# Decoder layer: retention, cross-attention and gated feed-forward with layer norms

A Trainium2 kernel in Tile, and a series of changes to it. Each change is traced through the code, then its result is given.

The kernel runs one decoder layer on 8 × 100 tokens of width 1024, held with features on partitions and tokens in two halves of 400 columns. Most matrix operands are split into a high and a low float32r part, and `mm3` adds three TensorE products into a PSUM bank; the eight banks carry the tags `a` (3), `s` (4) and `v` (1). Weights stream by DMA through three `wst` slots and four `w` slots, with ScalarE and VectorE doing most of the splits, and intermediate results travel through DRAM tiles such as `o1d`, `qd`, `zd2` and `hd`. In the first and last phases `seven` forms 2 × 2 block products from seven multiplications, and `in_turn` interleaves such units as generators. Order comes from the tracked reads and writes of each tile and from the release of its slot, while SBUF pools open and close on a left and a right stack.

## The inputs

The reference program's inputs, by name, type and shape:

~~~text
x: float32 [8, 100, 1024]
ctx_2048: float32 [8, 722, 1024]
L0_attn_Wq: float32 [1024, 1024]
L0_attn_Wk: float32 [1024, 1024]
L0_attn_Wv: float32 [1024, 2048]
L0_attn_Wg: float32 [1024, 2048]
L0_attn_Wo: float32 [2048, 1024]
L0_attn_g_norm_weight: float32 [256]
L0_xattn_wq: float32 [1024, 2048]
L0_xattn_wk: float32 [1024, 512]
L0_xattn_wv: float32 [1024, 512]
L0_xattn_wo: float32 [2048, 1024]
L0_xattn_wk_ctx: float32 [1024, 512]
L0_xattn_wv_ctx: float32 [1024, 512]
L0_xattn_q_norm_w: float32 [128]
L0_xattn_k_norm_w: float32 [128]
L0_ffn_w_gate: float32 [4096, 1024]
L0_ffn_w_up: float32 [4096, 1024]
L0_ffn_w_down: float32 [1024, 4096]
~~~

## The kernel

This version passes the check below.

~~~python
import math
import concourse.bass as bass
import concourse.tile as tile
from concourse import bass_isa, mybir
from concourse.masks import make_identity
from concourse._compat import with_exitstack
F32 = mybir.dt.float32
FR = mybir.dt.float32r
AF = mybir.ActivationFunctionType
ALU = mybir.AluOpType
PSUM = bass.MemoryType.PSUM
DRAM = bass.MemoryType.DRAM
RED = bass_isa.ReduceOp
P = 128
B, T, D = 8, 100, 1024
NB = 4
N = NB * T
KT = D // P
QT = KT // 2
SC, SH = 722, 362
SN = [SH, SC - SH]
NC = 7
ORDER = (6, 5, 0, 1, 2, 3, 4)
C5 = SC - 5 * P
R6 = SC + T - 6 * P
T6 = T - R6
N6 = 4 * R6
NH1 = 8
NKV = 4
NHID = 32
UNITS = NHID // 2
NEG = -1.0e30
LN_EXP = "natural_log_exp_and_others"
@with_exitstack
def decoder_layer(ctx, tc, xT, cT, w1, wo1, w2, wo2, wc, w3, wd, gw, qw, kw, trig, dec, mask, out):
    nc = tc.nc
    def sbuf(name, bufs, side=None):
        return tc.tile_pool(name=name, bufs=bufs, side=side, reuse_waits="tile")
    cp = ctx.enter_context(sbuf("const", 1))
    wp = ctx.enter_context(sbuf("wp", 1))
    dr = ctx.enter_context(tc.tile_pool(name="dr", bufs=1, space=DRAM))
    ps = ctx.enter_context(tc.tile_pool(name="ps", bufs=1, space=PSUM))
    banks = {"a": 3, "s": 4, "v": 1}
    def bank(tag):
        return ps.tile([P, 512], F32, tag=tag, name=tag, bufs=banks[tag])
    def f32(ap):
        return ap.bitcast(F32)
    def bt(ap):
        return ap.rearrange("p (b t) -> p b t", b=NB)
    def split(dst, src):
        split2(dst[:, 0], dst[:, 1], src)
    def split2(hi, lo, src):
        nc.scalar.copy(hi, src)
        nc.vector.tensor_tensor(lo, src, f32(hi), ALU.subtract)
    def load_w(src, w=None, parts=1):
        st = wp.tile([P, KT * P], F32, tag="wst", name="wst", bufs=3)
        if w is None:
            w = wp.tile([P, 2, KT * P], FR, tag="w", name="w", bufs=4)
        for i in range(parts):
            c = slice(i * KT * P // parts, (i + 1) * KT * P // parts)
            nc.sync.dma_start(out=st[:, c], in_=src[:, c])
            split(w[:, :, c], st[:, c])
        return w
    def load_ws(i):
        w = wp.tile([P, 2, KT * P], FR, tag="w", name="w", bufs=4)
        nc.sync.dma_start(out=f32(w), in_=f32(wcd[i]))
        return w
    def mm3(acc, lh, ll, rh, rl, start, stop, chain=False):
        nc.tensor.matmul(acc, lh, rh, start=start, stop=False, skip_group_check=chain)
        nc.tensor.matmul(acc, lh, rl, start=False, stop=False, skip_group_check=chain)
        nc.tensor.matmul(acc, ll, rh, start=False, stop=stop, skip_group_check=chain)
    def mmw(acc, w, k, rh, rl, start, stop):
        c = slice(k * P, (k + 1) * P)
        mm3(acc, w[:, 0, c], w[:, 1, c], rh, rl, start, stop)
    turn = [0]
    def acc_tag():
        turn[0] += 1
        return "as"[turn[0] % 2]
    def proj(w, z, n=N, tag="a"):
        acc = bank(tag)[:, :n]
        for k in range(KT):
            t = z[k // QT]
            mmw(acc, w, k, t[:, 0, k % QT, :n], t[:, 1, k % QT, :n], k == 0, k == KT - 1)
        return acc
    def ln_exp():
        tc.keep_in_program_order(nc.scalar.preload_act_table_set(LN_EXP))
    def inv_root(pool, ss, eps, n=N, pin=False):
        r = pool.tile([P, n], F32, tag="r0", name="r0")
        ln = nc.scalar.activation(r, ss, AF.Ln, bias=eps)
        if pin:
            tc.keep_in_program_order(ln)
        nc.scalar.activation(r, r, AF.Exp, scale=-0.5)
        q = pool.tile([P, n], F32, tag="r1", name="r1")
        nc.scalar.activation(q, r, AF.Square)
        nc.vector.scalar_tensor_tensor(q, ss, eps, q, ALU.add, ALU.mult)
        nc.vector.scalar_tensor_tensor(q, q, 3.0, r, ALU.subtract, ALU.mult)
        return q
    def all_red(pool, x, tag, op=RED.add):
        y = pool.tile([P, N], F32, tag=tag, name=tag)
        nc.gpsimd.partition_all_reduce(y, x, P, op)
        return y
    def rope(pool, acc, cosw, sinw, tag="t1", op=ALU.add):
        t1 = pool.tile([P, N], F32, tag=tag, name=tag)
        t2 = pool.tile([P, N], F32, tag="t2", name="t2")
        h = P // 2
        nc.scalar.copy(t2[0:h], acc[h:P])
        nc.scalar.copy(t2[h:P], acc[0:h])
        nc.vector.tensor_tensor(bt(t1), bt(acc), cosw[:, None, :].to_broadcast([P, NB, T]), ALU.mult)
        nc.vector.tensor_tensor(bt(t2), bt(t2), sinw[:, None, :].to_broadcast([P, NB, T]), ALU.mult)
        nc.vector.tensor_tensor(t1, t1, t2, op)
        return t1
    def tokens_first(pool, acc, copied=True):
        vt = acc
        if copied:
            vt = pool.tile([P, N], F32, tag="vt", name="vt", bufs=1)
            nc.scalar.copy(vt, acc)
        tr = bank("s")
        for b in range(NB):
            nc.tensor.transpose(tr[0:T, b * P:(b + 1) * P], vt[:, b * T:(b + 1) * T], ident)
        return tr[0:T]
    o1d = dr.tile([NH1, P, 2, 2, 2, N], FR, name="o1d")
    qd = dr.tile([NKV, 4, P, B, 2, T], FR, name="qd")
    kd = dr.tile([NKV, P, B, 2, T], FR, name="kd")
    vd = dr.tile([NKV, T, B, 2, P], FR, name="vd")
    o2d = dr.tile([B, P, NKV, 4, 2, T], FR, name="o2d")
    zd = dr.tile([2, P, KT, N], F32, name="zd")
    zd2 = dr.tile([2, P, KT, N], F32, name="zd2")
    wcd = dr.tile([2 * NKV, P, 2, KT * P], FR, name="wcd")
    hd = dr.tile([QT - 1, 7, P, 2, QT, N], FR, name="hd")
    h3d = dr.tile([4, P, 2, QT, N], FR, name="h3d")
    bp = ctx.enter_context(sbuf("big", 2 * KT // QT))
    def big(shape):
        return bp.tile(shape, FR, tag="big", name="big")
    ident = cp.tile([P, P], F32, name="ident")
    make_identity(nc, ident)
    onem = cp.tile([P, P], F32, name="onem")
    nc.vector.memset(onem, 1.0 / D)
    onem7 = cp.tile([P, P], F32, name="onem7")
    nc.vector.memset(onem7, 1.0 / (D - P))
    def const(v, name):
        t = cp.tile([P, 1], F32, name=name)
        nc.vector.memset(t, v)
        return t
    eps_ln = const(1e-5, "eps_ln")
    eps_o = const(256e-5, "eps_o")
    eps_k = const(128e-6, "eps_k")
    rks = []
    for i in range(2):
        rk = cp.tile([P, 6], F32, name=f"rk{i}")
        nc.vector.memset(rk, 1.0)
        rks.append(rk)
    msk = cp.tile([P, 2, T], F32, name="msk")
    wts = cp.tile([P, 4], F32, name="wts")
    gws = cp.tile([P, 2], F32, name="gws")
    kws = cp.tile([P, 1], F32, name="kws")
    tq = cp.tile([P, 2, T], F32, name="tq")
    tk = cp.tile([P, 2, T], F32, name="tk")
    def load_constants(p, trg):
        dcy = p.tile([T, NH1, T], F32, name="dcy", bufs=1)
        nc.sync.dma_start(out=dcy, in_=dec)
        nc.sync.dma_start(out=msk, in_=mask)
        nc.sync.dma_start(out=wts[:, 0:2], in_=gw)
        nc.sync.dma_start(out=wts[:, 2:3], in_=qw)
        nc.sync.dma_start(out=wts[:, 3:4], in_=kw)
        nc.vector.tensor_scalar(gws, wts[:, 0:2], -8.0, None, ALU.mult)
        nc.vector.tensor_scalar(kws, wts[:, 3:4], -0.5 * math.sqrt(P), None, ALU.mult)
        nc.vector.tensor_scalar(tq, trg[:, 2:4], wts[:, 2:3], None, ALU.mult)
        nc.vector.tensor_scalar(tk, trg[:, 2:4], wts[:, 3:4], None, ALU.mult)
        for t in (tq, tk):
            sw = p.tile([P, T], F32, tag="vt", name="sw", bufs=1)
            nc.vector.tensor_copy(sw, t[:, 1])
            nc.vector.tensor_copy(t[0:P // 2, 1], sw[P // 2:P])
            nc.vector.tensor_copy(t[P // 2:P, 1], sw[0:P // 2])
        return dcy
    def out_proj(half, w, load_o, res, yp, ybufs, p, make_z, dst, after=None):
        og = load_o(half)
        y = yp.tile([P, KT, N], F32, tag="y", name="y", bufs=ybufs)
        s1 = p.tile([P, N], F32, tag="s1", name="s1", bufs=2)
        first = 4 if half == 0 else 1
        for ms in [range(first)] + [[m] for m in range(first, KT)]:
            if half == 1 and KT - 1 in ms:
                early = norm_early(y, s1, p)
            accs = [bank(("aaasaaaa", "sssaaass")[half][m])[:, :N] for m in ms]
            for c in range(2):
                for m, acc in zip(ms, accs):
                    wt = load_w(w[m, c])
                    for k in range(KT):
                        kt = c * KT + k
                        rh, rl = og(kt)
                        a = acc if len(rh.shape) == 2 else bt(acc)
                        mmw(a, wt, k, rh, rl, kt == 0, kt == 2 * KT - 1)
            for m, acc in zip(ms, accs):
                rs = yp.tile([P, N], F32, tag="rs", name="rs", bufs=2)
                nc.sync.dma_start(out=rs, in_=res[half, :, m])
                if half == 1 and m == KT - 1:
                    nc.vector.tensor_tensor(rs, rs, early[0], ALU.subtract)
                nc.vector.tensor_tensor(y[:, m], acc, rs, ALU.add)
                if half == 0 or m < KT - 1:
                    add_up(s1, y, m)
        z = make_z(half)
        if half == 0:
            scaled(y, norm_root(y, s1, p), lambda m: dst[half, :, m], z)
        else:
            norm_late(y, early, p, lambda m: dst[half, :, m], z)
        if after is not None:
            after(half, y)
        return z
    def add_up(s1, y, m):
        if m > 0:
            nc.vector.tensor_tensor(s1, y[:, 0] if m == 1 else s1, y[:, m], ALU.add)
    def squares(y, p, ms):
        s2 = None
        for m in ms:
            sq = p.tile([P, y.shape[2]], F32, tag="sq", name="sq", bufs=2)
            nc.scalar.activation(sq, y[:, m], AF.Square)
            if s2 is None:
                s2 = sq
            else:
                s3 = p.tile([P, y.shape[2]], F32, tag="s2", name="s2", bufs=2)
                nc.vector.tensor_tensor(s3, s2, sq, ALU.add)
                s2 = s3
        return s2
    def scaled(y, r, dst, z=None):
        for m in range(KT):
            nc.vector.scalar_tensor_tensor(y[:, m], y[:, m], -0.5, r, ALU.mult, ALU.mult)
            if z is not None:
                split(z[m // QT][:, :, m % QT], y[:, m])
            nc.sync.dma_start(out=dst(m), in_=y[:, m])
    def norm_root(y, s1, p, idle_pe=False):
        n = y.shape[2]
        mean = bank("s")[:, :n]
        nc.tensor.matmul(mean, onem, s1, start=True, stop=True)
        for m in range(KT):
            nc.vector.tensor_tensor(y[:, m], y[:, m], mean, ALU.subtract)
        var = bank("v")[:, :n]
        for m in range(KT) if idle_pe else [KT]:
            ms = [m] if idle_pe else range(KT)
            nc.tensor.matmul(var, onem, squares(y, p, ms), start=m == 0 or not idle_pe, stop=m >= KT - 1)
        vs = p.tile([P, n], F32, tag="vs", name="vs")
        nc.scalar.copy(vs, var)
        return inv_root(p, vs, eps_ln, n)
    def norm_early(y, s1, p):
        n = y.shape[2]
        mean = bank("s")[:, :n]
        nc.tensor.matmul(mean, onem7, s1, start=True, stop=True)
        for m in range(KT - 1):
            nc.vector.tensor_tensor(y[:, m], y[:, m], mean, ALU.subtract)
        var = bank("v")[:, :n]
        nc.tensor.matmul(var, onem, squares(y, p, range(KT - 1)), start=True, stop=False)
        return mean, var
    def norm_late(y, early, p, dst, z):
        n = y.shape[2]
        delta = bank("s")[:, :n]
        nc.tensor.matmul(delta, onem, y[:, KT - 1], start=True, stop=True)
        nc.tensor.matmul(early[1], onem, squares(y, p, [KT - 1]), start=False, stop=True)
        vs = p.tile([P, n], F32, tag="vs", name="vs")
        nc.scalar.activation(vs, delta, AF.Square)
        nc.vector.tensor_tensor(vs, early[1], vs, ALU.subtract)
        r = inv_root(p, vs, eps_ln, n)
        for m in range(KT):
            nc.vector.tensor_tensor(y[:, m], y[:, m], delta, ALU.subtract)
        scaled(y, r, dst, z)
    H = QT * P
    def load_raw(src):
        st = wp.tile([P, KT * P], F32, tag="wst", name="wst", bufs=3)
        if isinstance(src, list):
            for i, s in enumerate(src):
                nc.sync.dma_start(out=st[:, i * H:(i + 1) * H].rearrange("p (u c) -> p u c", u=QT), in_=s)
        else:
            nc.sync.dma_start(out=st, in_=src)
        return st
    def w_split(src):
        w = wp.tile([P, 2, KT * P], FR, tag="w", name="w", bufs=4)
        split(w, src)
        return w
    def seven(pool, src0, src1, zb, tags, temp=None, got=None, into=None):
        r0, r1 = load_raw(src0), load_raw(src1)
        a11, a12, a21, a22 = r0[:, :H], r0[:, H:], r1[:, :H], r1[:, H:]
        x, y, z = (bank(t)[:, :N] for t in tags)
        def prod(acc, wt, b, start=True, stop=True):
            t, c = wt
            for k in range(QT):
                e = slice(c * H + k * P, c * H + (k + 1) * P)
                mm3(acc, t[:, 0, e], t[:, 1, e], zb[b][:, 0, k], zb[b][:, 1, k],
                    start and k == 0, stop and k == QT - 1, True)
        def first(acc, name):
            with tc.high_priority():
                if into is not None:
                    nc.vector.tensor_tensor(into[name], acc, into[name], ALU.add)
                    return None
                t = temp()
                nc.scalar.copy(t, acc)
            return t
        def rest(t, acc, name):
            with tc.high_priority():
                t = t if into is None else into[name]
                nc.vector.tensor_tensor(t, acc, t, ALU.add)
            if got is not None:
                got(name, t)
        ta = w_split(r0)
        v = pool.tile([P, 2 * H], F32, tag="ws", name="ws", bufs=1)
        nc.vector.tensor_tensor(v[:, :H], a21, a22, ALU.add)
        nc.vector.tensor_tensor(a21, a11, a21, ALU.subtract)
        nc.vector.tensor_tensor(a11, v[:, :H], a11, ALU.subtract)
        nc.vector.tensor_tensor(v[:, H:], a12, a11, ALU.subtract)
        yield
        prod(x, (ta, 0), "b11")
        p1 = first(x, "c11")
        td = pool.tile([P, 2, H], FR, tag="wd", name="wd", bufs=1)
        split(td, a11)
        yield
        prod(z, (ta, 1), "b21")
        rest(p1, z, "c11")
        tb = w_split(r1)
        yield
        prod(x, (td, 0), "t2", start=False)
        u2 = first(x, "c21")
        yield
        prod(y, (tb, 0), "t3")
        p7 = first(y, "c22")
        tv = w_split(v)
        yield
        prod(x, (tv, 0), "t1", start=False)
        rest(p7, x, "c22")
        yield
        prod(y, (tb, 1), "t4", start=False)
        rest(u2, y, "c21")
        yield
        prod(x, (tv, 1), "b22", start=False)
        if into is not None:
            rest(None, x, "c12")
        else:
            got("c12", x)
    def in_turn(units):
        at = sorted((7 * i + 2 * j, i) for i in range(len(units)) for j in range(-1, 7))
        started = {}
        for _, i in at:
            make, then = units[i]
            if i not in started:
                started[i] = make()
            try:
                next(started[i])
            except StopIteration:
                then()
    with sbuf("l1", 2) as p:
        def temp():
            return p.tile([P, N], F32, tag="tp", name="tp", bufs=10)
        zb = {}
        for half in range(2):
            for j in (1, 2):
                zb["b%d%d" % (j, half + 1)] = big([P, 2, QT, N])
            if half == 0:
                w0 = load_w(w1[0, 0], parts=4)
            for k in range(KT):
                xs = temp()
                nc.sync.dma_start(out=xs, in_=xT[half, :, k])
                split(zb["b%d%d" % (k // QT + 1, half + 1)][:, :, k % QT], xs)
            if half == 0:
                wk0 = load_w(w1[0, 1])
                trg = p.tile([P, 4, T], F32, name="trg", bufs=1)
                nc.sync.dma_start(out=trg, in_=trig)
        x = [[zb["b11"], zb["b21"]], [zb["b12"], zb["b22"]]]
        dcy = load_constants(p, trg)
        def mixed(k):
            if k == 0:
                for name in ("t1", "t2", "t3"):
                    zb[name] = p.tile([P, 2, QT, N], FR, tag="zt", name=name, bufs=3)
            r = {}
            for name, half, kk in (("b11", 0, k), ("b12", 1, k), ("b21", 0, QT + k), ("b22", 1, QT + k)):
                r[name] = temp()
                nc.sync.dma_start(out=r[name], in_=xT[half, :, kk])
            r["t3"] = temp()
            for name, dst, a, b in (("t3", "t3", "b22", "b12"), ("t1", "b12", "b12", "b11"),
                                    ("t2", "b22", "b22", "b12"), ("t4", "b21", "b21", "b22")):
                nc.vector.tensor_tensor(r[dst], r[a], r[b], ALU.subtract)
                if name == "t4":
                    r4.append(r[dst])
                else:
                    split(zb[name][:, :, k], r[dst])
        r4 = []
        HB = ((0, 0), (1, 1), (0, 1), (1, 0))
        qk, v, oo, ss = {}, {}, {}, {}
        def of_qk(half, i, acc):
            qk[half, i] = rope(p, acc, trg[:, 2 * i], trg[:, 2 * i + 1], f"qk{i}", ALU.subtract)
        def of_v(half, blk, acc, copied):
            tr = tokens_first(p, acc, copied)
            v[half, blk] = p.tile([T, NB * P], F32, tag=f"v{blk}", name="vv")
            nc.scalar.copy(v[half, blk], tr)
        def core(h):
            for half in range(2):
                q, k = qk[half, 0], qk[half, 1]
                pf = p.tile([T, NB, T], F32, tag="pf", name="pf")
                s = bt(bank("v")[0:T, :N])
                for b in range(NB):
                    e = slice(b * T, (b + 1) * T)
                    nc.tensor.matmul(s[:, b], k[:, e], q[:, e], start=True, stop=True)
                nc.vector.tensor_tensor(pf, s, dcy[:, h, None, :].to_broadcast([T, NB, T]), ALU.mult)
                ot = p.tile([P, 2, N], F32, tag="ot", name="ot")
                sq = p.tile([P, 2, N], F32, tag="sq", name="sq", bufs=1)
                for blk in range(2):
                    vv = v[half, blk]
                    o = bank("s")[:, :N]
                    for b in range(NB):
                        nc.tensor.matmul(bt(o)[:, b], vv[:, b * P:(b + 1) * P], pf[:, b], start=True, stop=True)
                    nc.scalar.activation(ot[:, blk], o, AF.Copy, scale=gws[:, blk:blk + 1])
                    nc.scalar.activation(sq[:, blk], o, AF.Square)
                nc.vector.tensor_tensor(sq[:, 0], sq[:, 0], sq[:, 1], ALU.add)
                oo[half], ss[half] = ot, all_red(p, sq[:, 0], "ss")
            w = wp.tile([P, 2, KT * P], FR, tag="w", name="w", bufs=4)
            st = load_raw(wc[h])
            nc.scalar.copy(w[:, 0], st)
            nc.scalar.activation(w[:, 1], f32(w[:, 0]), AF.Copy, scale=-1.0)
            nc.sync.dma_start(out=f32(wcd[h]), in_=f32(w))
            nc.gpsimd.dma_start(out=f32(wcd[h])[:, 1], in_=st, accum_op=ALU.add)
        def gated(h, g):
            ln_exp()
            rs = [inv_root(p, ss[half], eps_o, pin=True) for half in range(2)]
            for half, r in enumerate(rs):
                t = oo[half]
                nc.vector.tensor_tensor(t, t, r[:, None, :].to_broadcast([P, 2, N]), ALU.mult)
                for blk in range(2):
                    nc.vector.tensor_tensor(t[:, blk], t[:, blk], g[half, blk], ALU.mult)
                of = p.tile([P, 2, N], FR, tag="of", name="of", bufs=1)
                split2(of, t, t)
                nc.sync.dma_start(out=f32(o1d[h, :, half, :, 0]), in_=f32(of))
                nc.sync.dma_start(out=f32(o1d[h, :, half, :, 1]), in_=t)
        def silu(acc, t=None):
            t = temp() if t is None else t
            nc.scalar.activation(t, acc, AF.Silu)
            return t
        for i in range(2):
            for half in range(2):
                of_qk(half, i, proj((w0, wk0)[i], x[half]))
            mixed(i)
        for blk in range(2):
            w = load_w(w1[0, 2 + blk])
            for half in range(2):
                of_v(half, blk, proj(w, x[half]), True)
            mixed(2 + blk)
        core(0)
        wg = [load_w(w1[0, 4 + blk]) for blk in range(2)]
        gated(0, {(half, blk): silu(proj(wg[blk], x[half])) for half in range(2) for blk in range(2)})
        zb["t4"] = big([P, 2, QT, N])
        for k in range(QT):
            split(zb["t4"][:, :, k], r4[k])
        C = ("c11", "c22", "c21", "c12")
        def unit(h, i, then):
            c = {}
            return (lambda: seven(p, w1[h, i], w1[h, i + 1], zb, "ass", temp, c.__setitem__),
                    lambda: then(h, [(hb, c[name]) for hb, name in zip(HB, C)]))
        def after_qk(h, c):
            for (half, i), acc in c:
                of_qk(half, i, acc)
        def after_v(h, c):
            for (half, blk), acc in c:
                of_v(half, blk, acc, (half, blk) == HB[3])
            core(h)
        def after_g(h, c):
            gated(h, {hb: silu(acc, None if hb == HB[3] else acc) for hb, acc in c})
        in_turn([unit(h, i, then) for h in range(1, NH1) for i, then in ((0, after_qk), (2, after_v), (4, after_g))])
    def load_o1(half):
        t = [big([P, 2, 2, 2, N]) for _ in range(4)]
        for h in range(NH1):
            nc.sync.dma_start(out=f32(t[h // 2][:, h % 2]), in_=f32(o1d[h, :, half]))
        return lambda k: (t[k // 4][:, k // 2 % 2, k % 2, 0], t[k // 4][:, k // 2 % 2, k % 2, 1])
    z1pool = sbuf("z1", 4)
    z1p = z1pool.__enter__()
    with sbuf("ln1", 1) as p:
        z1 = [out_proj(half, wo1, load_o1, xT, p, 2, p, lambda _: [z1p.tile([P, 2, QT, N], FR, tag="z", name="z")
                                                                 for _ in range(2)], zd) for half in range(2)]
    kapool = sbuf("ka", 2, "right")
    ka = kapool.__enter__()
    cz = []
    def load_context(b):
        cz.clear()
        for hf in range(2):
            n = SN[hf]
            z = [big([P, 2, QT, SH]) for _ in range(2)]
            for k in range(0, KT, 2):
                cs = wp.tile([P, KT * P], F32, tag="wst", name="cs", bufs=3)
                cs = cs[:, :2 * n].rearrange("p (k n) -> p k n", k=2)
                nc.sync.dma_start(out=cs, in_=cT[b, :, k:k + 2, hf * SH:hf * SH + n])
                split(z[k // QT][:, :, k % QT:k % QT + 2, :n], cs)
            cz.append(z)
    def context_keys(kv):
        kall = ka.tile([P, 2, SC + T], FR, tag="kall", name="kall")
        wk = load_ws(2 * kv)
        sq = ka.tile([P, SC], F32, tag="ksq", name="ksq", bufs=1)
        ss = ka.tile([P, 6 * P], F32, tag="kss", name="kss", bufs=1)
        row = dr.tile([6, P], F32, tag="row", name="row", bufs=2)
        nc.gpsimd.memset(ss[:, SC:], 1.0)
        def step(hf):
            n, at = SN[hf], slice(hf * SH, hf * SH + SN[hf])
            acc = proj(wk, cz[hf], n)
            nc.scalar.activation(sq[:, at], acc, AF.Square)
            nc.gpsimd.partition_all_reduce(ss[:, at], sq[:, at], P, RED.add)
            nc.scalar.activation(kall[:, 0, at], acc, AF.Copy, scale=kws)
            nc.vector.scalar_tensor_tensor(kall[:, 1, at], acc, kws, f32(kall[:, 0, at]), ALU.mult, ALU.subtract)
            if hf:
                nc.sync.dma_start(out=row.rearrange("c p -> (c p)")[None, :], in_=ss[0:1])
        return step, (kall, row)
    def context_values(kv):
        wv = load_ws(2 * kv + 1)
        vt = ka.tile([P, SC], F32, bufs=1, tag="cvt", name="cvt")
        for hf in range(2):
            copy = nc.scalar.copy if hf == 0 else nc.vector.tensor_copy
            copy(vt[:, hf * SH:hf * SH + SN[hf]], proj(wv, cz[hf], SN[hf]))
        return vt
    early = []
    with sbuf("l2", 2) as p:
        for kv in range(NKV):
            for i0, i1 in ((0, 4), (4, 6)) if kv == 0 else ((0, 2), (2, 4), (4, 6)):
                if (kv, i0) == (0, 4):
                    load_context(0)
                ws = [load_w(w2[kv, i]) for i in range(i0, i1)]
                if (kv, i0) in ((1, 2), (2, 2)):
                    step, kept = context_keys(kv - 1)
                    early.append(kept)
                if (kv, i0) in ((1, 2), (2, 0), (2, 2), (3, 0)):
                    step(i0 == 0)
                for half in range(2):
                    bs = slice(half * NB, (half + 1) * NB)
                    for i in range(i0, i1):
                        acc = proj(ws[i - i0], z1[half], tag=acc_tag())
                        if i == 5:
                            tr = tokens_first(p, acc).rearrange("p (b d) -> p b d", b=NB)
                            vs = p.tile([T, NB, 2, P], FR, tag="vs", name="vs", bufs=1)
                            split2(vs[:, :, 0], vs[:, :, 1], tr)
                            nc.sync.dma_start(out=f32(vd[kv, :, bs]), in_=f32(vs))
                            continue
                        sq = p.tile([P, N], F32, tag="sq", name="sq")
                        nc.scalar.activation(sq, acc, AF.Square)
                        ss = all_red(p, sq, "ss")
                        tb = tq if i < 4 else tk
                        t = rope(p, acc, tb[:, 0], tb[:, 1])
                        r = inv_root(p, ss, eps_k)
                        nc.vector.scalar_tensor_tensor(
                            t, t, -0.5 if i < 4 else -0.5 * math.sqrt(P), r, ALU.mult, ALU.mult)
                        d = p.tile([P, NB, 2, T], FR, tag="d", name="d", bufs=3)
                        split2(d[:, :, 0], d[:, :, 1], bt(t))
                        nc.sync.dma_start(out=f32(qd[kv, i, :, bs] if i < 4 else kd[kv, :, bs]), in_=f32(d))
    z1pool.__exit__(None, None, None)
    y2pool = sbuf("y2", 1)
    y2p = y2pool.__enter__()
    with sbuf("cx", 2) as p, sbuf("c1", 1) as p1:
        for b in range(B):
            if b > 0:
                load_context(b)
            for kv in range(NKV):
                if early:
                    kall, row = early.pop(0)
                else:
                    step, (kall, row) = context_keys(kv)
                    step(0)
                    step(1)
                nc.sync.dma_start(out=f32(kall[:, :, SC:]), in_=f32(kd[kv, :, b]))
                vall = p.tile([P, NC, 2, P], FR, tag="vall", name="vall")
                nc.sync.dma_start(out=f32(vall[C5:P, 5]), in_=f32(vd[kv, 0:P - C5, b]))
                nc.sync.dma_start(out=f32(vall[0:R6, 6]), in_=f32(vd[kv, P - C5:T, b]))
                q = p.tile([P, 4, 2, T], FR, tag="q", name="q")
                nc.sync.dma_start(out=f32(q).rearrange("p h l t -> p h (l t)"),
                                  in_=f32(qd[kv, :, :, b]).rearrange("h p l t -> p h (l t)"))
                vt = context_values(kv)
                for c0, c1, rows in ((0, 3, P), (3, 5, P), (5, 6, C5)):
                    tr = bank("s")
                    for c in range(c0, c1):
                        nc.tensor.transpose(tr[0:rows, (c - c0) * P:(c - c0 + 1) * P], vt[:, c * P:c * P + rows], ident)
                    src = tr[0:rows, 0:(c1 - c0) * P].rearrange("p (c d) -> p c d", d=P)
                    split2(vall[0:rows, c0:c1, 0], vall[0:rows, c0:c1, 1], src)
                rr = p.tile([P, 6], F32, tag="rr", name="rr")
                with nc.allow_non_contiguous_dma("a row turned into a column"):
                    nc.sync.dma_start(out=rr, in_=row.rearrange("c p -> p c"))
                r0 = p.tile([P, 6], F32, tag="rr0", name="rr0")
                nc.scalar.activation(r0, rr, AF.Ln, bias=eps_k)
                nc.scalar.activation(r0, r0, AF.Exp, scale=-0.5)
                r1 = p.tile([P, 6], F32, tag="rr1", name="rr1")
                nc.vector.tensor_tensor(r1, r0, r0, ALU.mult)
                nc.vector.scalar_tensor_tensor(r1, rr, eps_k, r1, ALU.add, ALU.mult)
                rk = rks[kv % 2]
                nc.vector.scalar_tensor_tensor(rk[:, 0:5], r1[:, 0:5], 3.0, r0[:, 0:5], ALU.subtract, ALU.mult)
                nc.vector.scalar_tensor_tensor(rk[0:C5, 5:6], r1[0:C5, 5:6], 3.0, r0[0:C5, 5:6], ALU.subtract, ALU.mult)
                s = p1.tile([P, NC, N], F32, tag="s", name="s")
                mx = p.tile([P, N], F32, tag="mx", name="mx")
                def part(ap, c):
                    ap = bt(ap)
                    return ap[0:R6, :, T6:] if c == 6 else ap
                for j, c in enumerate(ORDER):
                    rows, n, t0 = (R6, N6, T6) if c == 6 else (P, N, 0)
                    sp = bank("s")[0:rows, :n]
                    kh, kl = (kall[:, i, c * P:c * P + rows] for i in range(2))
                    mm3(bt(sp), kh, kl, q[:, :, 0, t0:], q[:, :, 1, t0:], True, True)
                    sc = s[0:rows, j, :n]
                    if c >= 5:
                        nc.vector.scalar_tensor_tensor(
                            bt(sc), bt(sp), rk[:, 5:6] if c == 5 else 1.0,
                            msk[0:rows, c - 5, None, t0:].to_broadcast([rows, 4, T - t0]), ALU.mult, ALU.add)
                    else:
                        nc.scalar.activation(sc, sp, AF.Copy, scale=rk[:, c:c + 1])
                        nc.vector.tensor_tensor(mx, s[:, 1] if j == 2 else mx, sc, ALU.max)
                    if j == 2:
                        m6 = part(mx, 6)
                        nc.vector.tensor_tensor(m6, m6, bt(s[0:R6, 0, :N6]), ALU.max)
                mb = all_red(p, mx, "mb", RED.max)
                ph = p1.tile([P, NC, N], FR, tag="ph", name="ph")
                pl = p1.tile([P, NC, N], FR, tag="pl", name="pl")
                sm = p.tile([P, N], F32, tag="mx", name="sm")
                for j0, j1 in ((0, 1), (1, 3), (3, 5), (5, 7)):
                    if j0 == 0:
                        e = s[0:R6, 0, :N6]
                        nc.vector.tensor_tensor(bt(e), bt(e), part(mb, 6), ALU.subtract)
                        hl = ph[0:R6, 0, :N6], pl[0:R6, 0, :N6]
                    else:
                        e = s[:, j0:j1]
                        nc.vector.tensor_tensor(e, e, mb[:, None, :].to_broadcast([P, j1 - j0, N]), ALU.subtract)
                        hl = ph[:, j0:j1], pl[:, j0:j1]
                    nc.scalar.activation(e, e, AF.Exp)
                    split2(*hl, e)
                    for j in range(max(j0, 2), j1):
                        nc.vector.tensor_tensor(sm, s[:, 1] if j == 2 else sm, s[:, j], ALU.add)
                    if j0 == 1:
                        s6 = part(sm, 6)
                        nc.vector.tensor_tensor(s6, s6, bt(s[0:R6, 0, :N6]), ALU.add)
                sb = all_red(p, sm, "mb")
                ov = bank("v")[:, :N]
                for j in (1, 0, 2, 3, 4, 5, 6):
                    c = ORDER[j]
                    rows, n = (R6, N6) if c == 6 else (P, N)
                    o = bt(ov)[:, :, T6:] if c == 6 else bt(ov)
                    mm3(o, vall[0:rows, c, 0], vall[0:rows, c, 1], bt(ph[0:rows, j, :n]), bt(pl[0:rows, j, :n]),
                        j == 1, j == NC - 1)
                r = p.tile([P, N], F32, bufs=1, tag="r0", name="r0")
                nc.scalar.activation(r, sb, AF.Ln)
                nc.scalar.activation(r, r, AF.Exp, scale=-1.0)
                nc.vector.tensor_tensor(sb, sb, r, ALU.mult)
                nc.vector.scalar_tensor_tensor(r, sb, 2.0, r, ALU.subtract, ALU.mult)
                of = p.tile([P, N], F32, bufs=1, tag="ofs", name="ofs")
                nc.vector.scalar_tensor_tensor(of, ov, -1.0, r, ALU.mult, ALU.mult)
                oh = p.tile([P, 4, 2, T], FR, bufs=1, tag="oh", name="oh")
                split2(oh[:, :, 0], oh[:, :, 1], bt(of))
                nc.sync.dma_start(out=f32(o2d[b, :, kv]), in_=f32(oh))
    def load_o2(half):
        t = [big([P, NB, 4, 2, T]) for _ in range(NKV)]
        for g in range(NKV):
            nc.sync.dma_start(
                out=f32(t[g]).rearrange("p b h l t -> p b (h l t)"),
                in_=f32(o2d[half * NB:(half + 1) * NB, :, g]).rearrange("b p h l t -> p b (h l t)"))
        return lambda k: (t[k // 4][:, :, k % 4, 0], t[k // 4][:, :, k % 4, 1])
    kapool.__exit__(None, None, None)
    fp = ctx.enter_context(sbuf("fp", 1, "right"))
    z2p = ctx.enter_context(sbuf("z2", 1, "right"))
    zb = {}
    def z_tile():
        return z2p.tile([P, 2, QT, N], FR, tag="z", name="z", bufs=3)
    def f_tile():
        return fp.tile([P, 2, QT, N], FR, tag="f", name="f")
    b12 = f_tile()
    def make_z2(half):
        return [b12 if half == 1 else z_tile(), z_tile()]
    def after2(half, y):
        if half == 0:
            return
        for name in ("t1", "t2", "t3", "t4"):
            zb[name] = big([P, 2, QT, N])
        def put(name, j, a, b):
            t = y2p.tile([P, N], F32, tag="mix", name="mix", bufs=3)
            nc.vector.tensor_tensor(t, a, b, ALU.subtract)
            split(zb[name][:, :, j], t)
            return t
        for j in range(QT):
            r = []
            for k in (j, QT + j):
                r.append(y2p.tile([P, N], F32, tag="rs", name="rs", bufs=2))
                nc.sync.dma_start(out=r[-1], in_=zd2[0, :, k])
            t2 = put("t2", j, y[:, QT + j], put("t1", j, y[:, j], r[0]))
            put("t3", j, y[:, QT + j], y[:, j])
            put("t4", j, r[1], t2)
    with sbuf("lnp2", 1) as p:
        z2 = [out_proj(half, wo2, load_o2, zd, y2p, 1, p, make_z2, zd2, after2) for half in range(2)]
    zb["b11"], zb["b21"], zb["b22"] = z2[0][0], z2[0][1], z2[1][1]
    sppool = sbuf("sp", 1, "right")
    sp = sppool.__enter__()
    def temp():
        return sp.tile([P, N], F32, tag="s", name="s", bufs=10)
    C = ("c11", "c12", "c21", "c22")
    ws = [[load_w(w3[i, part]) for part in range(2)] for i in range(2)]
    gs = {}
    for half in range(2):
        for i in range(2):
            ag, au = (proj(w, z2[half], tag=acc_tag()) for w in ws[i])
            t = temp()
            nc.scalar.activation(t, ag, AF.Silu)
            nc.vector.tensor_tensor(t, t, au, ALU.mult)
            gs[C[2 * i + half]] = t
    y2pool.__exit__(None, None, None)
    ffpool = sbuf("ff", 1)
    ff = ffpool.__enter__()
    ORDER7 = ("b11", "b21", "b22", "t1", "t3", "t2", "t4")
    gates, hid = {}, {}
    def gated_block(u, name, acc):
        if u not in hid:
            hid[u] = ff.tile([P, 4, N], F32, tag="r", name="r")
        r = hid[u]
        at = r[:, C.index(name)]
        if acc is None:
            nc.vector.tensor_copy(at, gs[name])
        else:
            nc.vector.tensor_tensor(at, acc, gates[u, name], ALU.mult)
        done[u] = done.get(u, 0) + 1
        if done[u] == 4:
            combine(u, r)
    done = {}
    def combine(u, r):
        h = ff.tile([P, 7, N], FR, tag="h", name="h")
        q, j = u // QT, u % QT
        if q == QT - 1:
            split2(h[:, 0:4], r, r)
            nc.sync.dma_start(out=f32(h3d[:, :, 0, j]).rearrange("c p n -> p c n"), in_=f32(h[:, 0:4]))
            nc.sync.dma_start(out=f32(h3d[:, :, 1, j]).rearrange("c p n -> p c n"), in_=r)
            return
        t = ff.tile([P, 4, N], F32, tag="t", name="t")
        pairs = r.rearrange("p (i x) n -> p i x n", x=2)
        nc.vector.tensor_tensor(t[:, 0:2], pairs[:, :, 1], r[:, 0:2], ALU.subtract)
        nc.vector.tensor_tensor(t[:, 2], r[:, 3], t[:, 0], ALU.subtract)
        nc.vector.tensor_tensor(t[:, 3], r[:, 2], t[:, 2], ALU.subtract)
        split2(h[:, 3:7], t, t)
        split2(h[:, 1:3], r[:, 2:4], r[:, 2:4])
        split2(h[:, 0], r[:, 0], r[:, 0])
        to = lambda a, b, l: f32(hd[q, a:b, :, l, j]).rearrange("c p n -> p c n")
        nc.sync.dma_start(out=to(0, 7, 0), in_=f32(h))
        nc.sync.dma_start(out=to(0, 1, 1), in_=r[:, 0:1])
        nc.sync.dma_start(out=to(1, 3, 1), in_=r[:, 2:4])
        nc.sync.dma_start(out=to(3, 7, 1), in_=t)
    def gate_unit(u):
        def got(name, acc):
            t = temp() if name == "c12" else acc
            nc.scalar.activation(t, acc, AF.Silu)
            gates[u, name] = t
        return lambda: seven(fp, w3[2 * u, 0], w3[2 * u + 1, 0], zb, "ass", temp, got), lambda: None
    def up_unit(u):
        return (lambda: seven(fp, w3[2 * u, 1], w3[2 * u + 1, 1], zb, "ass", temp,
                              lambda name, acc: gated_block(u, name, acc)), lambda: after_up(u))
    pools = []
    def after_up(u):
        if u == QT:
            load_chunk(0, down_order[:1])
        elif u == UNITS - 2:
            load_y(fp)
        elif u == UNITS - 1:
            ffpool.__exit__(None, None, None)
            sppool.__exit__(None, None, None)
            load_y(ctx.enter_context(sbuf("yy", 1)))
            pools.append(sbuf("hk", 1))
            hk = pools[0].__enter__()
            slots[0:0] = [lambda: hk.tile([P, 2, QT, N], FR, tag="h", name="h", bufs=2)] * 2
    slots = [f_tile, z_tile, z_tile] + [lambda: big([P, 2, QT, N])] * 4 + [z_tile]
    down_order = ("b11", "b21", "t2", "t3", "t1", "t4", "b22")
    chunk = {}
    y2 = []
    def next_slot():
        slots.append(slots.pop(0))
        return slots[-1]()
    def load_chunk(q, names):
        for name in names:
            chunk[q, name] = next_slot()
            nc.sync.dma_start(out=f32(chunk[q, name]), in_=f32(hd[q, ORDER7.index(name)]))
    def load_y(pool):
        for _ in range(2):
            m = 2 * len(y2)
            y2.append(pool.tile([P, 2, 2 * N], F32, tag="y", name="y", bufs=2))
            for half in range(2):
                nc.sync.dma_start(out=y2[-1][:, :, half * N:(half + 1) * N], in_=zd2[half, :, m:m + 2])
    class rows:
        shape = (P, KT, N)
        def __init__(self, half):
            self.at = slice(half * N, (half + 1) * N)
        def __getitem__(self, key):
            return y2[key[1] // 2][:, key[1] % 2, self.at]
    def down_w(q, m):
        w = wd[q * QT:(q + 1) * QT, m // QT].rearrange("u p c -> p u c")
        c = m % QT * 2 * P
        return [w[:, :, c + i * P:c + (i + 1) * P] for i in range(2)]
    def down_unit(q, m):
        def make():
            if m == 0 and q == 0:
                load_chunk(0, down_order[1:])
            z = {name: chunk[q, name] for name in ORDER7}
            into = {"c%d%d" % (i + 1, j + 1): y2[m // 2][:, i, j * N:(j + 1) * N] for i in range(2) for j in range(2)}
            return seven(fp, down_w(q, m), down_w(q, m + 1), z, "ass", into=into)
        def then():
            if m != 2:
                return
            if q < QT - 2:
                load_chunk(q + 1, down_order)
            else:
                for half in range(2):
                    z3.append([next_slot() for _ in range(2)])
                    for i in range(2):
                        nc.sync.dma_start(out=f32(z3[half][i]), in_=f32(h3d[2 * i + half]))
        return make, then
    for name in C:
        gated_block(0, name, None)
    z3 = []
    in_turn([unit(u) for u in range(1, UNITS) for unit in (gate_unit, up_unit)]
            + [down_unit(q, m) for q in range(QT - 1) for m in range(0, KT, 2)])
    pools[0].__exit__(None, None, None)
    ln_exp()
    with sbuf("ln3", 2, "right") as lnp:
        for half in range(2):
            y = rows(half)
            s1 = lnp.tile([P, N], F32, tag="s1", name="s1", bufs=2)
            for m in range(KT):
                acc = proj(w_split(load_raw(down_w(QT - 1, m))), z3[half], tag=acc_tag())
                nc.vector.tensor_tensor(y[:, m], y[:, m], acc, ALU.add)
                add_up(s1, y, m)
            r = norm_root(y, s1, lnp, idle_pe=half == 1)
            scaled(y, r, lambda m, half=half: out[:, m, half * N:(half + 1) * N])
def _chunks(w, n):
    import numpy as np
    K, M = w.shape
    a = w.reshape(K // (n * P), n, P, M // P, P)
    return np.ascontiguousarray(a.transpose(3, 0, 2, 1, 4)).reshape(M // P, K // (n * P), P, n * P)
def _constants():
    import numpy as np
    inv = 1.0 / 10000.0 ** (np.arange(0, P, 2, dtype=np.float32) / np.float32(P))
    fr = np.arange(T, dtype=np.float32)[:, None] * inv.astype(np.float32)[None, :]
    cos, sin = np.cos(fr).T, np.sin(fr).T
    c = np.concatenate([cos, cos], 0)
    s = np.concatenate([sin, -sin], 0)
    sc = np.float32(P ** -0.5)
    trig = np.stack([c * sc, s * sc, c, s], 1).astype(np.float32)
    gamma = 1.0 - np.exp2(-5.0 - np.arange(NH1, dtype=np.float64))
    i = np.arange(T)
    diff = i[None, :] - i[:, None]
    d = np.where(diff[None] >= 0, np.exp2(np.log2(gamma)[:, None, None] * np.maximum(diff, 0)[None]), 0.0)
    dec = np.ascontiguousarray(d.transpose(1, 0, 2)).astype(np.float32)
    own = np.where(diff < 0, np.float32(NEG), np.float32(0.0)).astype(np.float32)
    mask = np.zeros((P, 2, T), np.float32)
    mask[C5:, 0] = own[:P - C5]
    mask[:R6, 1] = own[P - C5:]
    return trig, dec, mask
def kernel(**inputs):
    import numpy as np
    import concourse.bacc as bacc
    from concourse.bass_utils import run_bass_kernel_spmd as run
    a = {k: np.asarray(v) for k, v in inputs.items()}
    xT = a["x"].reshape(2, N, KT, P).transpose(0, 3, 2, 1)
    cT = a["ctx_2048"].reshape(B, SC, KT, P).transpose(0, 3, 2, 1)
    q, k, v, g = (_chunks(a["L0_attn_W" + c], KT)[:, 0] for c in "qkvg")
    w1 = np.concatenate([q[:, None], k[:, None], v.reshape(NH1, 2, P, -1), g.reshape(NH1, 2, P, -1)], 1)
    wo1 = _chunks(a["L0_attn_Wo"], KT)
    q, k, v = (_chunks(a["L0_xattn_w" + c], KT)[:, 0] for c in "qkv")
    w2 = np.concatenate([q.reshape(NKV, 4, P, -1), k[:, None], v[:, None]], 1)
    wo2 = _chunks(a["L0_xattn_wo"], KT)
    k, v = (_chunks(a["L0_xattn_w%s_ctx" % c], KT)[:, 0] for c in "kv")
    wc = np.stack([k, v], 1).reshape(2 * NKV, P, -1)
    g, u = (_chunks(a["L0_ffn_w_" + c].T, KT)[:, 0] for c in ("gate", "up"))
    w3 = np.stack([g, u], 1)
    wd = _chunks(a["L0_ffn_w_down"].T, 2).reshape(2, QT, UNITS, P, 2 * P).transpose(2, 0, 3, 1, 4)
    wd = wd.reshape(UNITS, 2, P, KT * P)
    gw = a["L0_attn_g_norm_weight"].reshape(2, P).T
    qw = a["L0_xattn_q_norm_w"].reshape(P, 1)
    kw = a["L0_xattn_k_norm_w"].reshape(P, 1)
    trig, dec, mask = _constants()
    ins = dict(xT=xT, cT=cT, w1=w1, wo1=wo1, w2=w2, wo2=wo2, wc=wc, w3=w3, wd=wd, gw=gw, qw=qw, kw=kw,
               trig=trig, dec=dec, mask=mask)
    nc = bacc.Bacc("TRN2", target_bir_lowering=False, num_devices=1)
    arrays, args = {}, []
    for name, arr in ins.items():
        arr = np.ascontiguousarray(arr)
        arrays["in_" + name] = arr
        args.append(nc.dram_tensor("in_" + name, arr.shape, mybir.dt.from_np(arr.dtype), kind="ExternalInput").ap())
    args.append(nc.dram_tensor("out_y", (P, KT, 2 * N), F32, kind="ExternalOutput").ap())
    with tile.TileContext(nc, schedule_with_timeline_sim=True) as tc:
        decoder_layer(tc, *args)
    r = run(nc, [arrays], core_ids=[0])
    y = np.asarray(r.results[0]["out_y"])
    return np.ascontiguousarray(y.reshape(P, KT, B, T).transpose(2, 3, 1, 0)).reshape(B, T, D)
~~~

## The check

Each version is built for the chip and then run in the instruction-level simulator with its race detector on. The run must end, and the outputs must be finite and agree with the reference within bounds. A version can fail by a data race (a PSUM bank conflict among them), a semaphore race, a deadlock, NaN or inf, wrong values, a read of memory that it has not written, or a refusal by the build. The simulator fills memory that was never written with NaN and refuses most reads of bytes that still belong to an earlier tile. Tile gives a tile its slot at its first write; tiles of one tag take their slots in the order in which the code first writes them, while other ready work may be reordered; a deadlock over slots is found when the kernel is built.

## Change 1, to the kernel above

~~~diff
--- before.py
+++ after.py
@@ -269,8 +269,9 @@
         else:
             nc.sync.dma_start(out=st, in_=src)
         return st
-    def w_split(src):
-        w = wp.tile([P, 2, KT * P], FR, tag="w", name="w", bufs=4)
+    def w_split(src, w=None):
+        if w is None:
+            w = wp.tile([P, 2, KT * P], FR, tag="w", name="w", bufs=4)
         split(w, src)
         return w
     def seven(pool, src0, src1, zb, tags, temp=None, got=None, into=None):
@@ -543,6 +544,11 @@
     y2pool = sbuf("y2", 1)
     y2p = y2pool.__enter__()
     with sbuf("cx", 2) as p, sbuf("c1", 1) as p1:
+        ph = p1.tile([P, NC, N], FR, name="ph")
+        pl = p1.tile([P, NC, N], FR, name="pl")
+        valls = [p1.tile([P, NC, 2, P], FR, name=f"vall{i}") for i in range(2)]
+        for t in [ph[:, 0], pl[:, 0]] + [v[:, 6] for v in valls]:
+            nc.gpsimd.memset(f32(t), 0.0)
         for b in range(B):
             if b > 0:
                 load_context(b)
~~~

The change gives `w_split` an optional destination and, before the loop over `b`, allocates `ph`, `pl` and two `valls` tiles in `p1` and zeroes parts of them. Two things are to be checked: whether the loop's own `ph` and `pl` tiles can take their slots after the new ones, and whether SBUF holds `vall0` and `vall1` beside every pool open or reserved at that point.

The new `ph` and `pl` carry no tag, so their names are their tags, the same tags as the loop's `ph` and `pl`, and `c1` has one buffer per tag. The only access to the new pair is the memset of block 0; the loop then rebinds both names. After that memset each slot is released and the loop's first write can take it, so this place holds and adds no bytes.

`vall0` and `vall1` are new tags of 7 × 2 × 128 × 4 = 7,168 bytes per partition. With `s`, `ph` and `pl` at 11,200 each, `c1` needs 47,936 bytes. The Trainium skill's page on SBUF gives about 208 KiB usable, 212,992 bytes. Beside `c1` stand `const` 4,192, `wp` 45,056, `big` 51,200, `ka` 22,080, `y2` 20,800 with its later `rs` and `mix`, and `cx` 33,728, which still holds the loop's own `vall`. Together they take 177,056.

About 35,900 bytes remain for a pool of 47,936, so `sbuf("c1", 1)` cannot be placed and the build refuses it.

Verdict: the build refuses it.

Result: the version was refused by the build.

~~~text
ValueError: Not enough space for pool "c1" with 46.8125 kb per partition, max_allocated=0 in MemoryType.SB. There was 34.9375 kb per partition left
  Pool allocated at kernel.py:546
  line 880, in kernel: decoder_layer(tc, *args)
~~~

## Change 2, to the kernel above

~~~diff
--- before.py
+++ after.py
@@ -128,7 +128,8 @@
     wcd = dr.tile([2 * NKV, P, 2, KT * P], FR, name="wcd")
     hd = dr.tile([QT - 1, 7, P, 2, QT, N], FR, name="hd")
     h3d = dr.tile([4, P, 2, QT, N], FR, name="h3d")
-    bp = ctx.enter_context(sbuf("big", 2 * KT // QT))
+    bigpool = sbuf("big", 2 * KT // QT)
+    bp = bigpool.__enter__()
     def big(shape):
         return bp.tile(shape, FR, tag="big", name="big")
     ident = cp.tile([P, P], F32, name="ident")
@@ -263,11 +264,7 @@
     H = QT * P
     def load_raw(src):
         st = wp.tile([P, KT * P], F32, tag="wst", name="wst", bufs=3)
-        if isinstance(src, list):
-            for i, s in enumerate(src):
-                nc.sync.dma_start(out=st[:, i * H:(i + 1) * H].rearrange("p (u c) -> p u c", u=QT), in_=s)
-        else:
-            nc.sync.dma_start(out=st, in_=src)
+        nc.sync.dma_start(out=st, in_=src)
         return st
     def w_split(src):
         w = wp.tile([P, 2, KT * P], FR, tag="w", name="w", bufs=4)
@@ -647,7 +644,8 @@
         return lambda k: (t[k // 4][:, :, k % 4, 0], t[k // 4][:, :, k % 4, 1])
     kapool.__exit__(None, None, None)
     fp = ctx.enter_context(sbuf("fp", 1, "right"))
-    z2p = ctx.enter_context(sbuf("z2", 1, "right"))
+    z2pool = sbuf("z2", 1, "right")
+    z2p = z2pool.__enter__()
     zb = {}
     def z_tile():
         return z2p.tile([P, 2, QT, N], FR, tag="z", name="z", bufs=3)
@@ -748,10 +746,10 @@
         elif u == UNITS - 1:
             ffpool.__exit__(None, None, None)
             sppool.__exit__(None, None, None)
-            load_y(ctx.enter_context(sbuf("yy", 1)))
             pools.append(sbuf("hk", 1))
             hk = pools[0].__enter__()
             slots[0:0] = [lambda: hk.tile([P, 2, QT, N], FR, tag="h", name="h", bufs=2)] * 2
+            load_y(hk)
     slots = [f_tile, z_tile, z_tile] + [lambda: big([P, 2, QT, N])] * 4 + [z_tile]
     down_order = ("b11", "b21", "t2", "t3", "t1", "t4", "b22")
     chunk = {}
@@ -775,17 +773,13 @@
             self.at = slice(half * N, (half + 1) * N)
         def __getitem__(self, key):
             return y2[key[1] // 2][:, key[1] % 2, self.at]
-    def down_w(q, m):
-        w = wd[q * QT:(q + 1) * QT, m // QT].rearrange("u p c -> p u c")
-        c = m % QT * 2 * P
-        return [w[:, :, c + i * P:c + (i + 1) * P] for i in range(2)]
     def down_unit(q, m):
         def make():
             if m == 0 and q == 0:
                 load_chunk(0, down_order[1:])
             z = {name: chunk[q, name] for name in ORDER7}
             into = {"c%d%d" % (i + 1, j + 1): y2[m // 2][:, i, j * N:(j + 1) * N] for i in range(2) for j in range(2)}
-            return seven(fp, down_w(q, m), down_w(q, m + 1), z, "ass", into=into)
+            return seven(fp, wd[q, m], wd[q, m + 1], z, "ass", into=into)
         def then():
             if m != 2:
                 return
@@ -809,11 +803,13 @@
             y = rows(half)
             s1 = lnp.tile([P, N], F32, tag="s1", name="s1", bufs=2)
             for m in range(KT):
-                acc = proj(w_split(load_raw(down_w(QT - 1, m))), z3[half], tag=acc_tag())
+                acc = proj(load_w(wd[QT - 1, m]), z3[half], tag=acc_tag())
                 nc.vector.tensor_tensor(y[:, m], y[:, m], acc, ALU.add)
                 add_up(s1, y, m)
             r = norm_root(y, s1, lnp, idle_pe=half == 1)
             scaled(y, r, lambda m, half=half: out[:, m, half * N:(half + 1) * N])
+    z2pool.__exit__(None, None, None)
+    bigpool.__exit__(None, None, None)
 def _chunks(w, n):
     import numpy as np
     K, M = w.shape
@@ -855,8 +851,7 @@
     wc = np.stack([k, v], 1).reshape(2 * NKV, P, -1)
     g, u = (_chunks(a["L0_ffn_w_" + c].T, KT)[:, 0] for c in ("gate", "up"))
     w3 = np.stack([g, u], 1)
-    wd = _chunks(a["L0_ffn_w_down"].T, 2).reshape(2, QT, UNITS, P, 2 * P).transpose(2, 0, 3, 1, 4)
-    wd = wd.reshape(UNITS, 2, P, KT * P)
+    wd = a["L0_ffn_w_down"].T.reshape(QT, QT, 2, P, KT, P).transpose(0, 4, 3, 2, 1, 5).reshape(QT, KT, P, KT * P)
     gw = a["L0_attn_g_norm_weight"].reshape(2, P).T
     qw = a["L0_xattn_q_norm_w"].reshape(P, 1)
     kw = a["L0_xattn_k_norm_w"].reshape(P, 1)
~~~

The change lays `wd` out by `(q, m)` on the host, loads its blocks whole, moves the last two `y2` tiles from `yy` into `hk`, and closes `z2pool` and `bigpool` explicitly. Two things are to be checked: whether each `wd[q, m]` holds the columns in the order of `down_w`, and whether the `y2` tiles from `hk` remain valid for every access in the `ln3` block.

Let W be the transposed `L0_ffn_w_down`. `down_w` and the list branch put `W[q*1024 + u*256 + i*128 + p, m*128 + c]` at column `i*512 + u*128 + c`. The host line's transpose to (q, m, p, i, u, c) gives that same column, so the layout holds.

`pools[0].__exit__` closes `hk` before `ln3` opens, yet `rows` uses `y2[2]` and `y2[3]`, now `hk` tiles, until `scaled` of half 1. `hk` spans bytes 100,448 to 138,848 per partition. `ln3`, 19,200 bytes beside `fp` and `z2`, starts at about 121,600, over `hk`. So `s1` of half 0 waits for `hk`'s tiles, whose release needs half 1's accesses.

`mean` of half 0 reads `s1` and precedes half 1 in tag `s`. `turn[0]` enters at 56, so even `m` takes `s` and odd `m` takes `a`. In half 1, `m` = 1, 3, 5 run; 0, 2, 4, 6 cannot write `s` and hold all four `w` slots. The `split` for `m` = 7 gets no slot, `y2[3]` misses its last add, and the circle closes: deadlock.

Verdict: it deadlocks.

Result: the version deadlocked.

~~~text
DeadlockException: Deadlock detected!
Tile w_23796 (needed by I-23798, InstTensorCopy from kernel.py::53) is waiting for a slot of tag 'w' (without tag= or offset=, a tile's tag is its name) of pool 'wp' (bufs=4); all of that tag's slots are held by w_23573, w_23636, w_23700, w_23764.
If the tiles on a line above must be live at the same time, raise bufs= for their tag or give some of them another tag.
  line 868, in kernel: with tile.TileContext(nc, schedule_with_timeline_sim=True) as tc:
~~~

## Change 3, to the kernel above

~~~diff
--- before.py
+++ after.py
@@ -269,8 +269,9 @@
         else:
             nc.sync.dma_start(out=st, in_=src)
         return st
-    def w_split(src):
-        w = wp.tile([P, 2, KT * P], FR, tag="w", name="w", bufs=4)
+    def w_split(src, w=None):
+        if w is None:
+            w = wp.tile([P, 2, KT * P], FR, tag="w", name="w", bufs=4)
         split(w, src)
         return w
     def seven(pool, src0, src1, zb, tags, temp=None, got=None, into=None):
@@ -543,6 +544,11 @@
     y2pool = sbuf("y2", 1)
     y2p = y2pool.__enter__()
     with sbuf("cx", 2) as p, sbuf("c1", 1) as p1:
+        ph = p1.tile([P, NC, N], FR, name="ph")
+        pl = p1.tile([P, NC, N], FR, name="pl")
+        valls = [p1.tile([P, NC, 2, P], FR, name=f"vall{i}") for i in range(2)]
+        for t in [ph[:, 0], pl[:, 0]] + [v[:, 6] for v in valls]:
+            nc.gpsimd.memset(f32(t), 0.0)
         for b in range(B):
             if b > 0:
                 load_context(b)
@@ -775,17 +781,13 @@
             self.at = slice(half * N, (half + 1) * N)
         def __getitem__(self, key):
             return y2[key[1] // 2][:, key[1] % 2, self.at]
-    def down_w(q, m):
-        w = wd[q * QT:(q + 1) * QT, m // QT].rearrange("u p c -> p u c")
-        c = m % QT * 2 * P
-        return [w[:, :, c + i * P:c + (i + 1) * P] for i in range(2)]
     def down_unit(q, m):
         def make():
             if m == 0 and q == 0:
                 load_chunk(0, down_order[1:])
             z = {name: chunk[q, name] for name in ORDER7}
             into = {"c%d%d" % (i + 1, j + 1): y2[m // 2][:, i, j * N:(j + 1) * N] for i in range(2) for j in range(2)}
-            return seven(fp, down_w(q, m), down_w(q, m + 1), z, "ass", into=into)
+            return seven(fp, wd[q, m], wd[q, m + 1], z, "ass", into=into)
         def then():
             if m != 2:
                 return
@@ -809,7 +811,7 @@
             y = rows(half)
             s1 = lnp.tile([P, N], F32, tag="s1", name="s1", bufs=2)
             for m in range(KT):
-                acc = proj(w_split(load_raw(down_w(QT - 1, m))), z3[half], tag=acc_tag())
+                acc = proj(load_w(wd[QT - 1, m]), z3[half], tag=acc_tag())
                 nc.vector.tensor_tensor(y[:, m], y[:, m], acc, ALU.add)
                 add_up(s1, y, m)
             r = norm_root(y, s1, lnp, idle_pe=half == 1)
@@ -855,8 +857,7 @@
     wc = np.stack([k, v], 1).reshape(2 * NKV, P, -1)
     g, u = (_chunks(a["L0_ffn_w_" + c].T, KT)[:, 0] for c in ("gate", "up"))
     w3 = np.stack([g, u], 1)
-    wd = _chunks(a["L0_ffn_w_down"].T, 2).reshape(2, QT, UNITS, P, 2 * P).transpose(2, 0, 3, 1, 4)
-    wd = wd.reshape(UNITS, 2, P, KT * P)
+    wd = a["L0_ffn_w_down"].T.reshape(QT, QT, 2, P, KT, P).transpose(0, 4, 3, 2, 1, 5).reshape(QT, KT, P, KT * P)
     gw = a["L0_attn_g_norm_weight"].reshape(2, P).T
     qw = a["L0_xattn_q_norm_w"].reshape(P, 1)
     kw = a["L0_xattn_k_norm_w"].reshape(P, 1)
~~~

The change lays `wd` out by `(q, m)` on the host, drops `down_w`, and allocates and partly zeroes `ph`, `pl` and two `valls` tiles before the loop over `b`. Two things are to be checked: whether SBUF has room for the added tiles beside every pool open or reserved there, and whether each `wd[q, m]` block has the order that `seven` and `proj` read.

`c1` opens with `cx` while `const`, `wp`, `big`, `y2` and the right-hand `ka` are open. Per partition these take 4,192, 45,056, 51,200, 20,800 and 22,080 bytes, and `cx` takes 33,728 for two `vall`, two `q` and its smaller tags: 177,056 in all. Of the roughly 212,992 bytes that the Trainium skill's page on SBUF calls usable, about 35,900 are left.

The new `ph` and `pl` share the loop's tags, so with `s` they make 3 × 11,200 bytes. `vall0` and `vall1` are tags of their own, 7,168 bytes each, although the loop still allocates `vall` in `cx`. `c1` therefore needs 47,936 bytes, about 12,000 more than there are.

The `wd` order is correct: the transpose to (q, m, p, i, u, c) puts row `q*1024 + u*256 + i*128 + p` at column `i*512 + u*128 + c`, where `seven` cuts at `H` = 512 and `proj` steps by 128. That does not matter here, since `sbuf("c1", 1)` finds no room and the build stops there.

Verdict: the build refuses it.

Result: the version was refused by the build.

~~~text
ValueError: Not enough space for pool "c1" with 46.8125 kb per partition, max_allocated=0 in MemoryType.SB. There was 34.9375 kb per partition left
  Pool allocated at kernel.py:546
  line 875, in kernel: decoder_layer(tc, *args)
~~~

## Change 4, to the kernel above

~~~diff
--- before.py
+++ after.py
@@ -263,11 +263,7 @@
     H = QT * P
     def load_raw(src):
         st = wp.tile([P, KT * P], F32, tag="wst", name="wst", bufs=3)
-        if isinstance(src, list):
-            for i, s in enumerate(src):
-                nc.sync.dma_start(out=st[:, i * H:(i + 1) * H].rearrange("p (u c) -> p u c", u=QT), in_=s)
-        else:
-            nc.sync.dma_start(out=st, in_=src)
+        nc.sync.dma_start(out=st, in_=src)
         return st
     def w_split(src):
         w = wp.tile([P, 2, KT * P], FR, tag="w", name="w", bufs=4)
@@ -751,10 +747,11 @@
             load_y(ctx.enter_context(sbuf("yy", 1)))
             pools.append(sbuf("hk", 1))
             hk = pools[0].__enter__()
-            slots[0:0] = [lambda: hk.tile([P, 2, QT, N], FR, tag="h", name="h", bufs=2)] * 2
+            hk_slots.append(lambda: hk.tile([P, 2, QT, N], FR, tag="h", name="h", bufs=2))
+            slots[0:0] = hk_slots * 2
     slots = [f_tile, z_tile, z_tile] + [lambda: big([P, 2, QT, N])] * 4 + [z_tile]
     down_order = ("b11", "b21", "t2", "t3", "t1", "t4", "b22")
-    chunk = {}
+    chunk, hk_slots = {}, []
     y2 = []
     def next_slot():
         slots.append(slots.pop(0))
@@ -785,7 +782,7 @@
                 load_chunk(0, down_order[1:])
             z = {name: chunk[q, name] for name in ORDER7}
             into = {"c%d%d" % (i + 1, j + 1): y2[m // 2][:, i, j * N:(j + 1) * N] for i in range(2) for j in range(2)}
-            return seven(fp, down_w(q, m), down_w(q, m + 1), z, "ass", into=into)
+            return seven(fp, wd[q, m], wd[q, m + 1], z, "ass", into=into)
         def then():
             if m != 2:
                 return
@@ -809,7 +806,7 @@
             y = rows(half)
             s1 = lnp.tile([P, N], F32, tag="s1", name="s1", bufs=2)
             for m in range(KT):
-                acc = proj(w_split(load_raw(down_w(QT - 1, m))), z3[half], tag=acc_tag())
+                acc = proj(load_w(wd[QT - 1, m]), z3[half], tag=acc_tag())
                 nc.vector.tensor_tensor(y[:, m], y[:, m], acc, ALU.add)
                 add_up(s1, y, m)
             r = norm_root(y, s1, lnp, idle_pe=half == 1)
@@ -855,8 +852,7 @@
     wc = np.stack([k, v], 1).reshape(2 * NKV, P, -1)
     g, u = (_chunks(a["L0_ffn_w_" + c].T, KT)[:, 0] for c in ("gate", "up"))
     w3 = np.stack([g, u], 1)
-    wd = _chunks(a["L0_ffn_w_down"].T, 2).reshape(2, QT, UNITS, P, 2 * P).transpose(2, 0, 3, 1, 4)
-    wd = wd.reshape(UNITS, 2, P, KT * P)
+    wd = a["L0_ffn_w_down"].T.reshape(QT, QT, 2, P, KT, P).transpose(0, 4, 3, 2, 1, 5).reshape(QT, KT, P, KT * P)
     gw = a["L0_attn_g_norm_weight"].reshape(2, P).T
     qw = a["L0_xattn_q_norm_w"].reshape(P, 1)
     kw = a["L0_xattn_k_norm_w"].reshape(P, 1)
~~~

The change lays `wd` out by `(q, m)` on the host, loads each block with one DMA, and keeps the `hk` tile maker in a list, `hk_slots`. Two things are to be checked: whether `wd[q, m]` puts every weight where `down_w` and the list branch of `load_raw` put it, and whether `slots` receives the same two `hk` entries at its head.

In the kernel above, `wd[u, m // QT]` keeps block `m` at columns `m % QT * 256`, and the list branch copies half `i` of unit `q*4 + u` to column `i*512 + u*128` of `st`. Row `q*1024 + u*256 + i*128 + p` of the transposed weight thus lands on partition `p`. The new host line reshapes rows to (q, u, i, p) and columns to (m, c), then transposes to (q, m, p, i, u, c): the same partition and column. Every remaining `load_raw` caller passes one array view, and `load_w` with one part does the same DMA and split, so this place holds.

`hk_slots` is assigned before `in_turn` runs, and `after_up(15)` appends to it once. `hk_slots * 2` is two references to one maker bound to the open `hk`, placed at the head of `slots`. Chunk 1 takes them for `b11` and `b21`, chunk 2 for `t3` and `t1`. For its slots the second pair waits for the `q` = 1 units, which read nothing of chunk 2, as in the kernel above. All four calls fall inside `in_turn`, before `pools[0].__exit__`.

Verdict: it passes the check.

Result: the version passed the check.
